# A change to a kernel

A Trainium2 kernel in raw Bass. Each change is traced through the code before it is run; then its result is given, and at the end why.

## The inputs

From the reference program:

~~~python
kernel_name = 'mk_conv_preact_d4_conv_nchw256_3a5a90'
~~~

The reference program's inputs, by name, type and shape:

~~~text
x: float32 [2, 256, 56, 56]
L0_conv_qkv_w: float32 [768, 256]
L0_conv_qkv_b: float32 [768]
L0_conv_proj_w: float32 [256, 256]
L0_conv_proj_b: float32 [256]
L0_conv_relative_bias: float32 [169, 8]
L1_conv_kernel: float32 [4, 4]
L2_conv_cfc: float32 [256, 2]
L2_conv_theta_w: float32 [128, 256]
L2_conv_theta_b: float32 [128]
L2_conv_phi_w: float32 [128, 256]
L2_conv_phi_b: float32 [128]
L2_conv_g_w: float32 [128, 256]
L2_conv_g_b: float32 [128]
L2_conv_out_w: float32 [256, 128]
L2_conv_out_b: float32 [256]
L3_conv_Wq: float32 [128, 256]
L3_conv_Wk: float32 [128, 256]
L3_conv_Wv: float32 [128, 256]
L3_conv_Wo: float32 [256, 128]
L3_conv_base_w: float32 [1, 1]
L3_conv_spline_w: float32 [1, 1, 8]
L3_conv_spline_scaler: float32 [1, 1]
~~~

## The kernel

This version passes the check below. Parts that the changes do not touch are left out, as marked.

~~~python
from contextlib import ExitStack, contextmanager
import numpy as np
import concourse.bass as bass
from concourse import mybir
F32 = mybir.dt.float32
ALU = mybir.AluOpType
ACT = mybir.ActivationFunctionType
AX = mybir.AxisListType
P = 128
B = 2
HALVES = 2
UNITS = B * HALVES
IMG = 56
L = IMG * IMG
CHUNK = 8 * IMG
CHUNKS = L // CHUNK
GN_EPS = 1e-5
WS = 7
GRID = IMG - WS + 1
KEYS = WS * WS
HEADS0 = 8
HD0 = 32
TILE = 2 * IMG
TILES = L // TILE
DY_STEP = 356
DX_STEP = 51
WIN = 4
COLS = (WS + 1) * WS * WIN
# ... lines 29 to 33 left out
PAIR_W = 104
ONEHOT_OFF = 147
BIAS_ROWS = GRID + IMG + 2 * (TILES - 1)
ONEHOT_W = ONEHOT_OFF + BIAS_ROWS + 36
BIAS_ROW = (WS * WIN + 6 * WIN) * HEADS0
# ... lines 39 to 44 left out
SUB = HALF // 4
KNOT_H = 2.4
KNOT_IN, KNOT_OUT = 1.2, 3.6
W_QKV, W_PROJ, W_THETA, W_PHI, W_G, W_OUT, W_Q3, W_K3, W_V3, W_O3, W_BLOCKS = \
# ... lines 49 to 67 left out
def window_mask():
# ... lines 69 to 71 left out
    for t in range(TILES):
        row = 2 * t + p // IMG
        for w in range(WIN):
            place = 2 * t + 50 * (p // IMG) + col - KEYS * w
# ... lines 76 to 95 left out
            def _(sp):
                for s in made:
                    sp.sem_clear(s)
class OnChip:
    pass
def conv_preact_kernel(nc, x, qkv_w, qkv_b, proj_w, proj_b, rel_bias, fir, cfc, theta_w, theta_b,
                       phi_w, phi_b, g_w, g_b, out_w, out_b, wq3, wk3, wv3, wo3, base_w, spline_w,
                       spline_scaler, mask_dram, spline_m, out):
    with ExitStack() as ctx:
        def sb(name, shape):
            return ctx.enter_context(nc.sbuf_tensor(name, shape, F32))
        m = OnChip()
        m.X = sb("X", [P, UNITS, L])
        m.WT = sb("WT", [P, W_BLOCKS, P])
# ... lines 110 to 114 left out
        m.qkvb = sb("qkvb", [P, 6])
        m.pbias = sb("pbias", [P, HALVES])
        m.vbias = sb("vbias", [P, HALVES * P])
# ... lines 118 to 127 left out
        bias_dram = nc.dram_tensor("bias_rows_dram", (BIAS_ROWS, BIAS_ROW), F32, kind="Internal").ap()
# ... lines 129 to 137 left out
def opening(nc, m, a, bias_dram):
    with ExitStack() as st:
        sem = st.enter_context(signals(nc, "load"))
        wnat = st.enter_context(nc.sbuf_tensor("wnat", [P, W_BLOCKS, P], F32))
        turned = [st.enter_context(nc.psum_tensor(f"turned{i}", [P, 4, P], F32)) for i in range(2)]
        sb = lambda name, shape: st.enter_context(nc.sbuf_tensor(name, shape, F32))
# ... lines 144 to 148 left out
        rows = [sb(f"bias_rows{k}", [P, BIAS_ROW]) for k in range(2)]
# ... lines 150 to 158 left out
        with nc.Block() as block:
            @block.sync
            def _(sp):
                sp.dma_start(wnat[:, W_QKV:W_QKV + 12, :].rearrange("p (o i) c -> p o (i c)", o=6),
                             a["qkv_w"].rearrange("(o p) c -> p o c", p=P)).then_inc(qkv_loaded, 16)
                for u in range(UNITS):
                    sp.dma_start(m.X[:, u, :], a["x"][u // 2, (u % 2) * P:(u % 2 + 1) * P].rearrange("c h w -> c (h w)")).then_inc(x_loaded[u], 16)
# ... lines 166 to 170 left out
                for w, at in ((a["out_w"], W_OUT), (a["wo3"], W_O3)):
                    sp.dma_start(wnat[:, at:at + 2, :], w.rearrange("(o p) c -> p o c", p=P)).then_inc(w_loaded, 16)
                for k, (u0, nu) in enumerate(blocks0):
                    sp.wait_ge(copied, k + 1)
                    sp.dma_start(bias_dram[u0:u0 + nu, :], rows[k][0:nu, :]).then_inc(stored, 16)
                sp.wait_ge(stored, 32)
# ... lines 177 to 222 left out
            def _(pe):
                def turn(n):
# ... lines 225 to 235 left out
                for k, (u0, nu) in enumerate(blocks0):
                    def place(s):
                        return m.onehot[:, ONEHOT_OFF + u0 + s:ONEHOT_OFF + u0 + s + nu]
                    for dy in range(WS):
                        for w in range(WIN):
                            at = (dy * WIN + w) * HEADS0
                            pe.matmul(rp[k][0:nu, at:at + HEADS0], place(6 * dy - KEYS * w), m.rb[:, 3, 3, :], start=True, stop=True)
                    for w in range(WIN):
                        for side in range(2):
                            at = (WS * WIN + w * 6 + 3 * side) * HEADS0
# ... lines 246 to 254 left out
            def _(dve):
# ... lines 256 to 259 left out
                def keep(n):
                    dve.wait_ge(w_turned, n + 1)
                    dve.tensor_copy(m.WT[:, 4 * n:4 * n + 4, :], turned[n % 2][:, :, :]).then_inc(w_copied, 1)
# ... lines 263 to 276 left out
                for k, (u0, nu) in enumerate(blocks0):
                    dve.wait_ge(laid_out, k + 1)
                    dve.tensor_copy(rows[k][0:nu, :], rp[k][0:nu, 0:BIAS_ROW]).then_inc(copied, 1)
# ... lines 280 to 295 left out
def group_norm_stats(nc, m, tag):
    with ExitStack() as st:
        sem = st.enter_context(signals(nc, tag))
        sb = lambda name, shape: st.enter_context(nc.sbuf_tensor(name + tag, shape, F32))
# ... lines 300 to 308 left out
        chain, moments, grouped, var_ready, std_ready = (sem(n) for n in ("gn_chain", "gn_moments", "gn_grouped", "gn_var", "gn_std"))
# ... lines 310 to 341 left out
            def _(pe):
                pe.wait_ge(moments, 2)
                pe.matmul(gp[:, :], m.group[:, :], e2[:, :, :].rearrange("p u s -> p (u s)"), start=True, stop=True).then_inc(grouped, 1)
            @block.scalar
            def _(act):
                act.wait_ge(var_ready, 1)
                act.activation(gstd[:, :], geps[:, :], ACT.Sqrt).then_inc(std_ready, 1)
                act.wait_ge(std_ready, 1)
def attention0(nc, m, b, mask_dram, bias_dram):
    scale = float(HD0) ** -0.5
    with ExitStack() as outer:
        keep = lambda name, shape: outer.enter_context(nc.sbuf_tensor(f"{name}_{b}", shape, F32))
        xn = keep("xn0", [P, HALVES, L])
# ... lines 355 to 363 stand in the diff
        sem = st.enter_context(signals(nc, f"p0_{b}"))
        qp = [st.enter_context(nc.psum_tensor(f"qp{i}_{b}", [P, 8, IMG], F32)) for i in range(4)]
        normed, cleared, q_made, q_placed, qb_ready = (sem(n) for n in ("xn_ready", "cleared", "q_made", "q_placed", "qb_ready"))
        with nc.Block() as block:
            @block.vector
            def _(dve):
                u = HALVES * b
                dve.tensor_scalar(xn[:, 0, :], m.X[:, u, :], m.rstd[:, u:u + 1], m.nbias[:, u:u + 1], ALU.mult, ALU.add).then_inc(normed, 1)
                dve.tensor_scalar(qb[:, :], m.qkvb[:, 0:2], scale, None, ALU.mult).then_inc(qb_ready, 1)
                dve.wait_ge(qb_ready, 1)
            @block.gpsimd
            def _(pool):
                pool.memset(Q[:, :, GRID * GRID:PAIR0 + 6], 0.0).then_inc(cleared, 1)
                pool.memset(Q[:, :, CORNER0 - 6:CORNER0], 0.0).then_inc(cleared, 1)
                pool.memset(O[:, :, :], 0.0).then_inc(cleared, 1)
                pool.wait_ge(cleared, 3)
            @block.tensor
            def _(pe):
                pe.wait_ge(normed, HALVES)
                for n in range(HALVES * CHUNKS):
                    k, o = n // HALVES, n % HALVES
                    if n >= 4:
                        pe.wait_ge(q_placed, n - 3)
                    for i in range(HALVES):
                        mm = pe.matmul(qp[n % 4][:, :, :].rearrange("p r c -> p (r c)"), m.WT[:, W_QKV + 2 * o + i, :],
                                       xn[:, i, CHUNK * k:CHUNK * (k + 1)], start=(i == 0), stop=(i == HALVES - 1))
                    mm.then_inc(q_made, 1)
            @block.scalar
            def _(act):
                u = HALVES * b + 1
                act.activation(xn[:, 1, :], m.X[:, u, :], ACT.Identity, bias=m.nbias[:, u:u + 1], scale=m.rstd[:, u:u + 1]).then_inc(normed, 1)
                act.wait_ge(qb_ready, 1)
                act.wait_ge(cleared, 2)
                for n in range(HALVES * CHUNKS):
# ... lines 398 to 400 left out
                    def place(dst, rows, cols):
                        src = qp[n % 4][:, rows[0] - 8 * k:rows[1] - 8 * k, cols[0]:cols[1]]
                        placed[0] = act.activation(dst, src, ACT.Identity, bias=qb[:, o:o + 1], scale=scale)
                    def span(at, rows, row_step, cols):
                        return Q[:, o, at:at + rows * row_step].rearrange("p (r c) -> p r c", c=row_step)[:, :, 0:cols]
                    r0, r1 = max(3, 8 * k), min(53, 8 * k + 8)
                    place(span((r0 - 3) * GRID, r1 - r0, GRID, GRID), (r0, r1), (3, 53))
                    place(span(PAIR0 + 6 * (r0 - 3) + 3, r1 - r0, 6, 3), (r0, r1), (0, 3))
                    place(span(PAIR0 + 6 * (r0 - 2), r1 - r0, 6, 3), (r0, r1), (53, 56))
                    if k == 0:
                        place(span(EXTRA + DX_STEP, 3, DX_STEP, GRID), (0, 3), (3, 53))
                        place(span(CORNER0, 4, 3, 3), (0, 4), (0, 3))
                        place(span(CORNER0 + 12, 4, 3, 3), (0, 4), (53, 56))
                    if k == CHUNKS - 1:
                        place(span(EXTRA + 4 * DX_STEP + BOTTOM_SHIFT, 3, DX_STEP, GRID), (53, 56), (3, 53))
                        place(span(CORNER0 + 24, 4, 3, 3), (52, 56), (0, 3))
# ... lines 417 to 423 stand in the diff
        ps = lambda name, shape: st.enter_context(nc.psum_tensor(f"{name}_{b}", shape, F32))
        xt = [sb(f"xt{r}", [P, HALVES, TILE]) for r in range(2)]
        qt = [sb(f"qt{r}", [P, HALVES, COLS]) for r in range(2)]
        kt = [sb(f"kt{r}", [P, HALVES, TILE]) for r in range(2)]
        vt = [sb(f"vt{r}", [TILE, HALVES * P]) for r in range(2)]
        rows = [sb(f"rows{r}", [TILE, BIAS_ROW]) for r in range(2)]
        mask = [sb(f"mask{r}", [TILE, COLS]) for r in range(2)]
        bias = [sb(f"bias{r}", [TILE, 4, HALVES, COLS]) for r in range(2)]
        A = [sb(f"A{r}", [TILE, 4, HALVES, COLS]) for r in range(2)]
        kvp = [ps(f"kvp{r}", [P, 512]) for r in range(2)]
        scp = ps("scp", [P, 4, 512])
        op = ps("op", [P, 512])
        xt_ready, qt_ready, kv_ready, bias_ready, scores_made, o_made, o_added, bias_zeroed = (
            sem(n) for n in ("xt_ready", "qt_ready", "kv_ready", "bias_ready", "scores_made", "o_made", "o_added", "bias_zeroed"))
# ... lines 438 to 443 stand in the diff
                for k in (1, 2):
                    front(eng, 2 * i + k, k % 2, i + k // 2)
                    back(eng, 2 * i + (k - 1), (k - 1) % 2, i)
            front(eng, TILES - 1, 1, TILES // 2 - 1)
            back(eng, TILES - 2, 0, TILES // 2 - 1)
            back(eng, TILES - 1, 1, TILES // 2 - 1)
        def nothing(eng, t, r, turn):
            pass
        def block_cols(view, t):
            return bass.AP(view.tensor, view.offset + 2 * t, [view.ap[0], [DY_STEP, WS + 1], [DX_STEP, WS], [1, WIN]])
        def fixed_cols(view):
            return view.rearrange("p (y x w) -> p y x w", y=WS + 1, x=WS)
        with nc.Block() as block:
            @block.sync
            def _(sp):
                def load(eng, t, r, turn):
                    eng.wait_ge(bias_ready, t + 1)
                    for q in range(2):
# ... lines 462 to 468 stand in the diff
                    eng.wait_ge(kv_made, t + 1)
                    eng.activation(xt[r][:, :, :], xn[:, :, bass.ds(TILE * t, TILE)], ACT.Copy).then_inc(xt_ready, 1)
                    eng.wait_ge(rows_loaded[r], 32 * (turn + 1))
                    eng.wait_ge(scores_added, t + 1)
                    for h in range(4):
                        for f in range(HALVES):
                            dst = bias[r][:, h, f, 0:WS * WS * WIN].rearrange("p (y x w) -> p y x w", y=WS, x=WS)
                            src = rows[r][:, 0:WS * WIN * HEADS0].rearrange("p (y w e) -> p y w e", y=WS, w=WIN)[:, :, :, 4 * f + h]
                            eng.activation(dst, src.unsqueeze(2).to_broadcast([TILE, WS, WS, WIN]), ACT.Copy)
                    for f in range(HALVES):
                        for w in range(WIN):
                            dst = bias[r][:, :, f, WS * WS * WIN:].rearrange("p h (x w) -> p h x w", w=WIN)[:, :, 1:WS, w]
                            at = WS * WIN * HEADS0 + w * 6 * HEADS0
                            src = rows[r][:, at:at + 6 * HEADS0].rearrange("p (s e) -> p e s", e=HEADS0)[:, 4 * f:4 * f + 4, :]
                            last = eng.activation(dst, src, ACT.Copy)
                    last.then_inc(bias_ready, 1)
# ... lines 485 to 487 left out
            def _(pool):
                def stage(eng, t, r, turn):
                    eng.wait_ge(scores_added, t + 1)
                    for f in range(HALVES):
                        eng.tensor_copy(fixed_cols(qt[r][:, f, :]), block_cols(Q[:, f, :], t)).then_inc(qt_ready, 1)
                def apply_mask(eng, t, r, turn):
                    eng.wait_ge(mask_loaded[r], 16 * (turn + 1))
                    eng.wait_ge(scores_added, t + 3)
                    a = A[r][:, :, :, :].rearrange("p h f c -> p (h f) c")
                    eng.tensor_tensor(a, a, mask[r][:, :].unsqueeze(1).to_broadcast([TILE, 8, COLS]), ALU.mult).then_inc(masked, 1)
                pool.sem_inc(masked, 2)
                for r in range(2):
                    pool.memset(bias[r][:, :, :, WS * WS * WIN:].rearrange("p h f c -> p (h f) c"), 0.0).then_inc(bias_zeroed, 1)
                ramp(pool, stage, apply_mask)
            @block.tensor
            def _(pe):
                def front(eng, t, r, turn):
                    eng.wait_ge(xt_ready, t + 1)
                    eng.wait_ge(kv_ready, 3 * (t + 1))
# ... lines 507 to 513 left out
                    mm.then_inc(kv_made, 1)
                    eng.wait_ge(kv_ready, 3 * (t + 3))
                    eng.wait_ge(qt_ready, HALVES * (t + 1))
                    eng.wait_ge(scores_added, t + 2)
                    for f in range(HALVES):
                        for h in range(4):
                            rows = slice(HD0 * h, HD0 * (h + 1))
                            mm = eng.matmul(scp[0:TILE, h, f * COLS:(f + 1) * COLS], kt[r][rows, f, :], qt[r][rows, f, :], start=True, stop=True)
                    mm.then_inc(scores_made, 1)
                def back(eng, t, r, turn):
                    eng.wait_ge(masked, t + 3)
                    eng.wait_ge(o_added, HALVES * (t + 1))
                    for f in range(HALVES):
                        for h in range(4):
                            rows = slice(HD0 * h, HD0 * (h + 1))
                            mm = eng.matmul(op[rows, f * COLS:(f + 1) * COLS], vt[r][:, f * P + HD0 * h:f * P + HD0 * (h + 1)],
                                            A[r][:, h, f, :], start=True, stop=True)
                    mm.then_inc(o_made, 1)
                pe.sem_inc(kv_made, 2)
                ramp(pe, front, back)
            @block.vector
# ... lines 535 to 540 stand in the diff
                    eng.wait_ge(scores_made, t + 1)
                    eng.wait_ge(bias_ready, t + 3)
                    eng.tensor_tensor(A[r][:, :, :, :].rearrange("p h f c -> p h (f c)"), scp[0:TILE, :, 0:HALVES * COLS],
                                      bias[r][:, :, :, :].rearrange("p h f c -> p h (f c)"), ALU.add).then_inc(scores_added, 1)
                def back(eng, t, r, turn):
                    eng.wait_ge(o_made, t + 1)
                    eng.wait_ge(o_added, HALVES * (t + 1))
                    for f in range(HALVES):
                        dst = block_cols(O[:, f, :], t)
                        eng.tensor_tensor(dst, dst, fixed_cols(op[:, f * COLS:(f + 1) * COLS]), ALU.add).then_inc(o_added, 1)
                dve.sem_inc(kv_ready, 6)
                dve.sem_inc(scores_added, 2)
                dve.sem_inc(o_added, HALVES)
# ... lines 554 to 560 stand in the diff
        ps = lambda name, shape: st.enter_context(nc.psum_tensor(f"{name}_{b}", shape, F32))
# ... lines 562 to 580 stand in the diff
        steps += [[0, 1], [2, 3]]
        corner = lambda s: s >= pairs
# ... lines 583 to 598 stand in the diff
                    pool.memset(rows[:, :, :, :, :].rearrange("p f w h q -> p (f w h q)"), 0.0).then_inc(q_zeroed, 1)
                pool.memset(emask[:, :, :].rearrange("p s q -> p (s q)"), 1.0).then_inc(mask_made, 1)
                pool.wait_ge(mask_made, 1)
                pool.affine_select(out=emask[:, 0, :], in_=emask[:, 0, :], compare_op=ALU.is_ge, fill=0.0, base=KEYS - 1, pattern=[[0, 3]],
                                   channel_multiplier=-1).then_inc(mask_made, 1)
                pool.affine_select(out=emask[:, 1, :], in_=emask[:, 1, :], compare_op=ALU.is_ge, fill=0.0, base=-(IMG - 1), pattern=[[0, 3]],
                                   channel_multiplier=1).then_inc(mask_made, 1)
            @block.scalar
            def _(act):
                def spread_queries():
                    for h in range(4):
                        rows = slice(HD0 * h, HD0 * (h + 1))
                        act.activation(qe[rows, :, :, h, :], Q[rows, :, PAIR0 + 6:PAIR0 + 6 + 6 * WINDOWS].rearrange("p f (n q) -> p f n q", q=6),
# ... lines 612 to 625 stand in the diff
                    act.wait_ge(o_made, s + 1)
# ... lines 627 to 637 stand in the diff
                for side in range(2):
                    at = ONEHOT_OFF - (IMG - 1) * side
                    c0 = 4 - 4 * side
                    mm = pe.matmul(sp_[0][0:PAIR_W, 24 * side:24 * side + 24], m.onehot[:, at:at + PAIR_W], m.rb[:, 3, c0:c0 + 3, :], start=True, stop=True)
                for c in range(4):
                    r0, c0 = 3 * (c // 2), 4 * (c % 2)
# ... lines 644 to 695 stand in the diff
            def _(dve):
                dve.wait_ge(eb_made, 1)
                dve.tensor_copy(ebias[:, :, :, :], sp_[0][0:PAIR_W, 0:48].rearrange("p (q f h) -> p f h q", q=6, f=HALVES)).then_inc(eb_ready, 1)
                for c in range(4):
                    src = sp_[1][0:KEYS, 96 * c:96 * c + 96].rearrange("p (q f h) -> p f h q", q=12, f=HALVES)
# ... lines 701 to 734 stand in the diff
        yp = [st.enter_context(nc.psum_tensor(f"yp{i}_{b}", [P, 512], F32)) for i in range(8)]
        y_made, y_added = sem("y_made"), sem("y_added")
        slots = EXTRA + DX_STEP
        spans = [(500 * k, 500) for k in range(5)] + [(slots, 314), (PAIR0 + 6, 294), (CORNER0, 48)]
        with nc.Block() as block:
            @block.tensor
            def _(pe):
                for n in range(2 * len(spans)):
                    f, (at, w) = n % 2, spans[n // 2]
                    if n >= 8:
                        pe.wait_ge(y_added, n - 7)
                    for i in range(HALVES):
                        mm = pe.matmul(yp[n % 8][:, 0:w], m.WT[:, W_PROJ + 2 * f + i, :], O[:, i, at:at + w], start=(i == 0), stop=(i == 1))
                    mm.then_inc(y_made, 1)
            @block.vector
            def _(dve):
                for n in range(2 * len(spans)):
# ... lines 752 to 755 left out
                    last = [None]
# ... lines 757 to 772 left out
                    last[0].then_inc(y_added, 1)
                dve.wait_ge(y_added, 2 * len(spans))
def blur1(nc, m):
# ... lines 776 to 780 left out
    with ExitStack() as st:
        sem = st.enter_context(signals(nc, "blur"))
# ... lines 783 to 785 left out
        cleared, padded, tapped, diag_ready, pe_summed, added = (
            sem(n) for n in ("pad_cleared", "padded", "tapped", "diag_ready", "pe_summed", "unit_added"))
        with nc.Block() as block:
            @block.gpsimd
            def _(pool):
                for r in range(2):
                    pool.memset(pad[r][:, :, :], 0.0).then_inc(cleared, 1)
            @block.scalar
            def _(act):
                for u in range(UNITS):
                    act.wait_ge(cleared, u % 2 + 1)
                    if u >= 2:
                        act.wait_ge(added, CHUNKS * (u - 1))
                    act.activation(pad[u % 2][:, PAD:PAD + IMG, PAD:PAD + IMG], m.X[:, u, :].rearrange("p (r c) -> p r c", c=IMG),
                                   ACT.Identity, bias=m.nbias[:, u:u + 1], scale=m.rstd[:, u:u + 1]).then_inc(padded, 1)
            @block.tensor
            def _(pe):
                pe.wait_ge(diag_ready, TAPS_PE)
                for u in range(UNITS):
                    pe.wait_ge(padded, u + 1)
                    for k in range(CHUNKS):
                        if u:
                            pe.wait_ge(added, CHUNKS * (u - 1) + k + 1)
                        for j, (a, b) in enumerate(places[:TAPS_PE]):
                            mm = pe.matmul(sums[k][:, 0:CHUNK], diag[j][:, :], pad[u % 2][:, a + 8 * k:a + 8 * (k + 1), b:b + IMG],
                                           start=(j == 0), stop=(j == TAPS_PE - 1))
                        mm.then_inc(pe_summed, 1)
# ... lines 813 to 852 left out
def attention2(nc, m):
    with ExitStack() as outer:
        keep = lambda name, shape: outer.enter_context(nc.sbuf_tensor(name, shape, F32))
# ... lines 856 to 866 left out
def channel_gate2(nc, m, gate_scale, gate_bias):
    with ExitStack() as st:
        sb = lambda name: st.enter_context(nc.sbuf_tensor(name, [P, UNITS], F32))
        mean, scaled, std, z, ez, r2, z0 = (sb("cg_" + n) for n in ("mean", "scaled", "std", "z", "ez", "r2", "z0"))
        sem = st.enter_context(signals(nc, "gate"))
        chain, var_ready, std_ready, z_ready, exp_ready = (sem(n) for n in ("chain", "var_ready", "std_ready", "z_ready", "exp_ready"))
# ... lines 873 to 876 left out
        with nc.Block() as block:
            @block.vector
            def _(dve):
# ... lines 880 to 888 left out
                dve.tensor_scalar(scaled[:, :], scaled[:, :], float(L) / (L - 1), 1e-5, ALU.mult, ALU.add).then_inc(var_ready, 1)
# ... lines 890 to 899 left out
            def _(act):
                act.wait_ge(var_ready, 1)
                act.activation(std[:, :], scaled[:, :], ACT.Sqrt).then_inc(std_ready, 1)
                act.wait_ge(z_ready, 1)
                act.activation(ez[:, :], z[:, :], ACT.Exp, scale=-1.0).then_inc(exp_ready, 1)
def project2(nc, m, b, theta, phi, gT, gate_scale, gate_bias):
    with ExitStack() as st:
        pp = [st.enter_context(nc.psum_tensor(f"pp{i}_{b}", [P, 512], F32)) for i in range(8)]
        sem = st.enter_context(signals(nc, f"p2_{b}"))
        s = st.enter_context(nc.sbuf_tensor(f"gated_{b}", [P, HALVES, L], F32))
        gated, made, kept_a, kept_v, with_s = (sem(n) for n in ("gated", "made", "kept_a", "kept_v", "with_s"))
        JOBS = 3 * CHUNKS
        with nc.Block() as block:
            @block.gpsimd
            def _(pool):
                pool.wait_ge(gated, HALVES)
                pool.memset(gT[0:P - TAIL2, KEY_TILES2 - 1, :], 0.0).then_inc(with_s, 1)
                for f in range(HALVES):
                    X = m.X[:, HALVES * b + f, :]
                    pool.tensor_tensor(X, X, s[:, f, :], ALU.add).then_inc(with_s, 1)
                pool.wait_ge(with_s, HALVES + 1)
            @block.vector
            def _(dve):
                for f in range(HALVES):
                    u = HALVES * b + f
                    dve.tensor_scalar(s[:, f, :], m.X[:, u, :], gate_scale[:, u:u + 1], gate_bias[:, u:u + 1], ALU.mult, ALU.add).then_inc(gated, 1)
                for k in range(CHUNKS):
                    low, tiles = (0, 4) if k < CHUNKS - 1 else (P - TAIL2, 1)
                    dve.wait_ge(made, 3 * k + 3)
                    dve.tensor_tensor(gT[low:P, 4 * k:4 * k + tiles, :], pp[(3 * k + 2) % 8][low:P, 0:P * tiles].rearrange("p (j c) -> p j c", j=tiles),
                                      m.gbias[low:P, :].unsqueeze(1).to_broadcast([P - low, tiles, P]), ALU.add).then_inc(kept_v, 1)
                dve.wait_ge(kept_v, CHUNKS)
            @block.scalar
            def _(act):
                for k in range(CHUNKS):
                    for j, dst in enumerate((theta, phi)):
                        act.wait_ge(made, 3 * k + j + 1)
                        act.activation(dst[:, CHUNK * k:CHUNK * (k + 1)], pp[(3 * k + j) % 8][:, 0:CHUNK], ACT.Identity, bias=m.bias2[:, j:j + 1]).then_inc(kept_a, 1)
                act.wait_ge(kept_a, 2 * CHUNKS)
            @block.tensor
            def _(pe):
                pe.wait_ge(gated, HALVES)
                for n in range(JOBS):
# ... lines 943 to 954 left out
                    else:
                        for q in range(4 if k < CHUNKS - 1 else 1):
                            at = min(P * (4 * k + q), L - P)
# ... lines 958 to 961 left out
def softmax2(nc, m, b, theta, phi, gT, nl):
# ... lines 963 to 970 left out
    with ExitStack() as st:
        sem = st.enter_context(signals(nc, f"a2_{b}"))
        sb = lambda name, shape: st.enter_context(nc.sbuf_tensor(f"a2_{name}_{b}", shape, F32))
        ps = lambda name, shape: st.enter_context(nc.psum_tensor(f"a2_{name}_{b}", shape, F32))
# ... lines 975 to 988 left out
        q_ready, s_made, s_copied, max_step, max_ready, exp_done, turned, copied_v, copied_a, pv_done, inv_ready, ones_set, spread_kept, share_made, shares_spread, o_placed = (
# ... lines 990 to 997 left out
        with nc.Block() as block:
            @block.gpsimd
            def _(pool):
                def stage_q(eng, u, r):
                    eng.wait_ge(s_made, 8 * (u + 1))
                    if halves(u) == 2:
                        eng.tensor_copy(q[r][:, :], theta[:, bass.ds(PAIR2 * u, PAIR2)]).then_inc(q_ready, 1)
                    else:
                        eng.tensor_copy(q[r][:, 0:P], theta[:, L - P:L]).then_inc(q_ready, 1)
                pool.memset(ones[:, :], 1.0).then_inc(ones_set, 1)
                pipeline(pool, TURNS2, [(stage_q, 0)])
            @block.tensor
            def _(pe):
                def scores(eng, u, r):
                    eng.wait_ge(q_ready, u + 1)
                    for h in range(halves(u)):
                        for g in range(4):
                            eng.wait_ge(s_copied, 8 * u + 4 * h + g + 1)
                            for j in range(2):
                                at = SUB2 * (2 * g + j)
                                mm = eng.matmul(scp[g % 2][:, j, 0:SUB2], q[r][:, P * h:P * (h + 1)], phi[:, at:at + SUB2], start=True, stop=True)
                            mm.then_inc(s_made, 1)
# ... lines 1020 to 1048 left out
            def _(dve):
# ... lines 1050 to 1067 left out
                def keep_spread(eng, u, r):
# ... lines 1069 to 1072 left out
                    place = nl[:, bass.ds(PAIR2 * u, PAIR2)] if halves(u) == 2 else nl[:, L - P:L]
# ... lines 1074 to 1092 left out
def project_out2(nc, m, b, nl):
    with ExitStack() as st:
        yp = [st.enter_context(nc.psum_tensor(f"y2p{i}_{b}", [P, 512], F32)) for i in range(8)]
        sem = st.enter_context(signals(nc, f"y2_{b}"))
# ... lines 1097 to 1099 left out
            def _(pe):
                for n in range(HALVES * CHUNKS):
                    f, k = n // CHUNKS, n % CHUNKS
                    if n >= 8:
                        pe.wait_ge(added, n - 7)
                    pe.matmul(yp[n % 8][:, 0:CHUNK], m.WT[:, W_OUT + f, :], nl[:, CHUNK * k:CHUNK * (k + 1)], start=True, stop=True).then_inc(made, 1)
            @block.vector
            def _(dve):
                for n in range(HALVES * CHUNKS):
                    f, k = n // CHUNKS, n % CHUNKS
                    dve.wait_ge(made, n + 1)
                    X = m.X[:, HALVES * b + f, CHUNK * k:CHUNK * (k + 1)]
                    dve.scalar_tensor_tensor(X, yp[n % 8][:, 0:CHUNK], m.bias2[:, 2 + f:3 + f], X, ALU.add, ALU.add).then_inc(added, 1)
                dve.wait_ge(added, HALVES * CHUNKS)
VW = 2 * HD3
# ... lines 1115 to 1147 left out
def attention3(nc, m, out):
    with ExitStack() as outer:
        keep = lambda name, shape: outer.enter_context(nc.sbuf_tensor(name, shape, F32))
        dram = lambda name, shape: nc.dram_tensor(name, shape, F32, kind="Internal").ap()
# ... lines 1152 to 1155 left out
        k.steps = [keep(f"diag_d{j + 1}", [P, P]) for j in range(2)]
# ... lines 1157 to 1159 left out
        k.v_dram = [dram(f"v3_dram{b}", (P, KEY_TILES3, 2 * V1)) for b in range(B)]
# ... lines 1161 to 1164 left out
def spline_constants3(nc, m, k):
    c = k.c
    with ExitStack() as st:
        prod = st.enter_context(nc.sbuf_tensor("sc_prod", [P, 8, 8], F32))
        scaled = st.enter_context(nc.sbuf_tensor("sc_scaled", [P, 8], F32))
        sem = st.enter_context(signals(nc, "sc"))
# ... lines 1171 to 1187 left out
def project3(nc, m, b, k3):
    scale = 1.0 / float(np.sqrt(HD3))
    with ExitStack() as st:
        sb = lambda name, shape: st.enter_context(nc.sbuf_tensor(f"{name}_{b}", shape, F32))
        xn = sb("xn3", [P, HALVES, L])
        Q, K = sb("Q3", [P, L]), sb("K3", [P, L])
        V = sb("V3", [P, KEY_TILES3, 2, V1])
        pp = [st.enter_context(nc.psum_tensor(f"p3p{i}_{b}", [P, 512], F32)) for i in range(8)]
        sem = st.enter_context(signals(nc, f"p3_{b}"))
        normed, made, kept_a, kept_v, ones_set, stored = (sem(n) for n in ("normed", "made", "kept_a", "kept_v", "ones_set", "stored"))
        JOBS = 3 * CHUNKS
        with nc.Block() as block:
            @block.gpsimd
            def _(pool):
                last = KEY_TILES3 - 1
                pool.memset(V[:, 0:last, :, VW:V1], 1.0).then_inc(ones_set, 1)
                pool.wait_ge(ones_set, 1)
                pool.memset(V[P - TAIL3:P, last, :, VW:V1], 1.0).then_inc(ones_set, 1)
                pool.wait_ge(ones_set, 2)
                pool.memset(V[0:P - TAIL3, last, :, :], 0.0).then_inc(ones_set, 1)
# ... lines 1208 to 1221 left out
            def _(dve):
                for f in range(HALVES):
                    u = HALVES * b + f
                    dve.tensor_scalar(xn[:, f, :], m.X[:, u, :], m.rstd[:, u:u + 1], m.nbias[:, u:u + 1], ALU.mult, ALU.add).then_inc(normed, 1)
                for k in range(CHUNKS):
                    dve.wait_ge(made, 3 * k + 3)
                    low, n = (0, 4) if k < CHUNKS3 - 1 else (P - TAIL3, 1)
                    dve.tensor_copy(V[low:P, 4 * k:4 * k + n, :, 0:VW],
                                    pp[(3 * k + 2) % 8][low:P, 0:P * n].rearrange("p (j h c) -> p j h c", j=n, h=2)).then_inc(kept_v, 1)
                dve.wait_ge(kept_v, CHUNKS)
            @block.scalar
            def _(act):
                for k in range(CHUNKS):
                    for j, dst in enumerate((Q, K)):
                        act.wait_ge(made, 3 * k + j + 1)
                        act.activation(dst[:, CHUNK * k:CHUNK * (k + 1)], pp[(3 * k + j) % 8][:, 0:CHUNK], ACT.Copy, scale=(scale, 1.0)[j]).then_inc(kept_a, 1)
                act.wait_ge(kept_a, 2 * CHUNKS)
            @block.tensor
            def _(pe):
                pe.wait_ge(normed, HALVES)
                for n in range(JOBS):
# ... lines 1243 to 1254 left out
                    else:
                        for q, tile in enumerate(tiles3(k)):
                            at = first_key3(tile)
# ... lines 1258 to 1261 left out
def kan_attention3(nc, m, k3, out):
    QUART = L // 4
    c, half_base, linear, steps = k3.c, k3.half_base, k3.linear, k3.steps
    with ExitStack() as st:
        sem = st.enter_context(signals(nc, "a3"))
        sb = lambda name, shape: st.enter_context(nc.sbuf_tensor(f"a3_{name}", shape, F32))
        ps = lambda name, shape: st.enter_context(nc.psum_tensor(f"a3_{name}", shape, F32))
        K = [sb(f"K{r}", [P, 4, SUB]) for r in range(2)]
# ... lines 1270 to 1286 left out
        scp = ps("scores", [P, 2, 512])
# ... lines 1288 to 1301 left out
        with nc.Block() as block:
            @block.sync
            def _(sp):
                def load_pair(p):
                    bb, pair = p // 2, p % 2
                    rows = k3.k_dram[bb][VW * pair:VW * (pair + 1), :].rearrange("p (g j c) -> p g j c", g=4, j=2)
# ... lines 1308 to 1559 left out
                def place(eng, t, r, p):
                    eng.wait_ge(inverted, t + 1)
                    eng.wait_ge(heads_folded, t + 1)
                    for h in range(2):
                        rows, cols = slice(QT3 * h, QT3 * (h + 1)), slice(HD3 * h, HD3 * (h + 1))
                        eng.activation(by_query[rows, cols], op[rows, cols], ACT.Copy, scale=rinv[rows, :]).then_inc(placed, 1)
# ... lines 1566 to 1607 left out
~~~

## The check

Each version is built for the chip and then run in the instruction-level simulator with its race detector on. The run must end, and the outputs must be finite and agree with the reference within bounds. A version can fail by a data race, a semaphore race, a deadlock, NaN or inf, wrong values, a read of memory that it has not written, or a refusal by the build. The simulator fills memory that was never written with NaN and refuses most reads of bytes that still belong to an earlier tile.

## Change 1, to the kernel above

~~~diff
--- before.py
+++ after.py
@@ -355,9 +355,10 @@
         Q = keep("Q0", [P, HALVES, QCOLS])
         O = keep("O0", [P, HALVES, QCOLS])
         qb = keep("qb0", [P, HALVES])
+        v_dram = nc.dram_tensor(f"v0_dram{b}", (L, HALVES * P), F32, kind="Internal").ap()
         project_queries0(nc, m, b, xn, Q, O, qb, scale)
-        row_pairs0(nc, m, b, xn, Q, O, mask_dram, bias_dram)
-        border0(nc, m, b, xn, Q, O)
+        row_pairs0(nc, m, b, xn, Q, O, mask_dram, bias_dram, v_dram)
+        border0(nc, m, b, xn, Q, O, v_dram)
         project_out0(nc, m, b, O)
 def project_queries0(nc, m, b, xn, Q, O, qb, scale):
     with ExitStack() as st:
@@ -417,7 +418,7 @@
                         place(span(CORNER0 + 36, 4, 3, 3), (52, 56), (53, 56))
                     placed[0].then_inc(q_placed, 1)
                 act.wait_ge(q_placed, HALVES * CHUNKS)
-def row_pairs0(nc, m, b, xn, Q, O, mask_dram, bias_dram):
+def row_pairs0(nc, m, b, xn, Q, O, mask_dram, bias_dram, v_dram):
     with ExitStack() as st:
         sem = st.enter_context(signals(nc, f"a0_{b}"))
         sb = lambda name, shape: st.enter_context(nc.sbuf_tensor(f"{name}_{b}", shape, F32))
@@ -438,6 +439,7 @@
         rows_loaded = [sem(f"rows_loaded{r}") for r in range(2)]
         mask_loaded = [sem(f"mask_loaded{r}") for r in range(2)]
         kv_made, scores_added, masked = (sem(n) for n in ("kv_made", "scores_added", "masked"))
+        kv_saved = [sem(f"kv_saved{r}") for r in range(2)]
         def ramp(eng, front, back):
             front(eng, 0, 0, 0)
             with eng.Fori(0, (TILES - 2) // 2) as i:
@@ -462,7 +464,15 @@
                         eng.dma_start(rows[r][q * IMG:(q + 1) * IMG, :], bias_dram[bass.ds(2 * t + GRID * q, IMG), :]).then_inc(rows_loaded[r], 16)
                     eng.wait_ge(masked, t + 1)
                     eng.dma_start(mask[r][:, :], mask_dram[bass.ds(t, 1)].rearrange("t p c -> p (t c)")).then_inc(mask_loaded[r], 16)
-                ramp(sp, load, nothing)
+                def save(eng, t, r, turn):
+                    eng.wait_ge(kv_ready, 3 * (t + 3))
+                    eng.dma_start(xn[:, :, bass.ds(TILE * t, TILE)], kt[r][:, :, :]).then_inc(kv_saved[r], 16)
+                    eng.dma_start(v_dram[bass.ds(TILE * t, TILE), :], vt[r][:, :]).then_inc(kv_saved[r], 16)
+                for r in range(2):
+                    sp.sem_inc(kv_saved[r], 32)
+                ramp(sp, load, save)
+                for r in range(2):
+                    sp.wait_ge(kv_saved[r], 32 * (TILES // 2 + 1))
             @block.scalar
             def _(act):
                 def stage(eng, t, r, turn):
@@ -535,6 +545,7 @@
             def _(dve):
                 def front(eng, t, r, turn):
                     eng.wait_ge(kv_made, t + 3)
+                    eng.wait_ge(kv_saved[r], 32 * (turn + 1))
                     for f in range(HALVES):
                         eng.tensor_scalar(kt[r][:, f, :], kvp[r][:, f * TILE:(f + 1) * TILE], m.qkvb[:, 2 + f:3 + f], None, ALU.add).then_inc(kv_ready, 1)
                     eng.tensor_tensor(vt[r][:, :], kvp[r][0:TILE, 2 * TILE:2 * TILE + 2 * P], m.vbias[0:TILE, :], ALU.add).then_inc(kv_ready, 1)
@@ -554,7 +565,8 @@
                 dve.sem_inc(bias_ready, 2)
                 ramp(dve, front, back)
                 dve.wait_ge(o_added, HALVES * (TILES + 1))
-def border0(nc, m, b, xn, Q, O):
+VALUES0 = 10
+def border0(nc, m, b, K, Q, O, v_dram):
     with ExitStack() as st:
         sem = st.enter_context(signals(nc, f"a0_{b}"))
         sb = lambda name, shape: st.enter_context(nc.sbuf_tensor(f"{name}_{b}", shape, F32))
@@ -562,19 +574,17 @@
         WINDOWS = WS * WS
         qe = sb("qe", [P, HALVES, WINDOWS, 4, 6])
         qc = sb("qc", [P, HALVES, 4, 4, 12])
-        ke = [sb(f"ke{r}", [P, HALVES, 2, PAIR_W]) for r in range(2)]
-        ve = [sb(f"ve{r}", [PAIR_W, 2, HALVES * P]) for r in range(2)]
-        ae = [sb(f"ae{r}", [PAIR_W, 2, HALVES, 48]) for r in range(2)]
+        ve = [sb(f"ve{r}", [PAIR_W, 2, HALVES * P]) for r in range(VALUES0)]
+        ae = [sb(f"ae{r}", [PAIR_W, 2, HALVES, 48]) for r in range(3)]
         emask = sb("emask", [PAIR_W, 2, 3])
         ebias = sb("ebias", [PAIR_W, HALVES, 4, 6])
         cbias = sb("cbias", [KEYS, 4, HALVES, 4, 12])
-        kp = [ps(f"kpe{r}", [P, 512]) for r in range(2)]
-        vp = [ps(f"vpe{r}", [P, 2, HALVES * P]) for r in range(2)]
-        sp_ = [ps(f"spe{r}", [P, 512]) for r in range(2)]
-        op = [ps(f"ope{r}", [P, 512]) for r in range(2)]
-        q_zeroed, eb_made, eb_ready, mask_made, qe_ready, k_made, v_made, ke_ready, ve_ready, s_made, s_taken, a_ready, o_made, o_placed = (
-            sem("e_" + n) for n in ("q_zeroed", "eb_made", "eb_ready", "mask_made", "qe_ready", "k_made", "v_made", "ke_ready",
-                                    "ve_ready", "s_made", "s_taken", "a_ready", "o_made", "o_placed"))
+        sp_ = [ps(f"spe{r}", [P, 512]) for r in range(3)]
+        op = [ps(f"ope{r}", [P, 512]) for r in range(3)]
+        q_zeroed, eb_made, eb_ready, mask_made, qe_ready, s_made, s_taken, a_ready, o_made, o_placed = (
+            sem("e_" + n) for n in ("q_zeroed", "eb_made", "eb_ready", "mask_made", "qe_ready",
+                                    "s_made", "s_taken", "a_ready", "o_made", "o_placed"))
+        v_loaded = [sem(f"e_v_loaded{r}") for r in range(VALUES0)]
         first_pixel = lambda j: 48 * IMG + 1 - 6 * IMG * (j // WS) - (IMG - 1) * (j % WS)
         steps = [[j for j in (2 * k, 2 * k + 1) if j < WINDOWS] for k in range(WINDOWS // 2 + 1)]
         pairs = len(steps)
@@ -583,16 +593,20 @@
         width = lambda s: KEYS if corner(s) else PAIR_W
         queries = lambda s: 12 if corner(s) else 6
         pixel = lambda s, n: CORNER_PIX[steps[s][n]] if corner(s) else first_pixel(steps[s][n])
-        slot = lambda s, n: n if corner(s) else len(steps[s]) - 1 - n
-        def keys(s, i):
-            at = [pixel(s, n) for n in range(len(steps[s]))]
-            low = min(at)
-            view = xn[:, i, low:low + 1]
-            return bass.AP(view.tensor, view.offset, [view.ap[0], [max(at) - low, len(at)], [1, width(s)]])
-        k_bank = lambda s, f: kp[s % 2][:, 2 * PAIR_W * f:2 * PAIR_W * f + len(steps[s]) * width(s)]
-        o_bank = lambda s: op[s % 2][:, 0:HALVES * len(steps[s]) * queries(s)].rearrange("p (f w q) -> p f w q", f=HALVES, q=queries(s))
-        s_bank = lambda s: sp_[s % 2][0:width(s), 0:len(steps[s]) * HALVES * 4 * queries(s)].rearrange("p (w f q) -> p w f q", f=HALVES, q=4 * queries(s))
+        o_bank = lambda s: op[s % 3][:, 0:HALVES * len(steps[s]) * queries(s)].rearrange("p (f w q) -> p f w q", f=HALVES, q=queries(s))
+        s_bank = lambda s: sp_[s % 3][0:width(s), 0:len(steps[s]) * HALVES * 4 * queries(s)].rearrange("p (w f q) -> p w f q", f=HALVES, q=4 * queries(s))
         with nc.Block() as block:
+            @block.sync
+            def _(sp):
+                for s in range(len(steps)):
+                    r = s % VALUES0
+                    if s >= VALUES0:
+                        sp.wait_ge(o_made, s - VALUES0 + 1)
+                    for n in range(len(steps[s])):
+                        at = pixel(s, n)
+                        sp.dma_start(ve[r][0:width(s), n, :], v_dram[at:at + width(s), :]).then_inc(v_loaded[r], 16 * (3 - len(steps[s])))
+                for r in range(VALUES0):
+                    sp.wait_ge(v_loaded[r], 32 * len(range(r, len(steps), VALUES0)))
             @block.gpsimd
             def _(pool):
                 for rows in (qe, qc):
@@ -612,14 +626,6 @@
                                        ACT.Copy).then_inc(qe_ready, 1)
                         act.activation(qc[rows, :, :, h, :], Q[rows, :, CORNER0:CORNER0 + 48].rearrange("p f (n q) -> p f n q", n=4),
                                        ACT.Copy).then_inc(qe_ready, 1)
-                def keep_k(s):
-                    act.wait_ge(k_made, s + 1)
-                    if s >= 2:
-                        act.wait_ge(s_made, s - 1)
-                    for f in range(HALVES):
-                        last = act.activation(ke[s % 2][:, f, :, :].rearrange("p w k -> p (w k)")[:, 0:len(steps[s]) * width(s)], k_bank(s, f),
-                                              ACT.Identity, bias=m.qkvb[:, 2 + f:3 + f])
-                    last.then_inc(ke_ready, 1)
                 def place(s):
                     nq, j = queries(s), steps[s][0]
                     at = CORNER0 + nq * j if corner(s) else PAIR0 + 6 + nq * j
@@ -627,11 +633,8 @@
                     act.activation(O[:, :, at:at + nq * len(steps[s])], o_bank(s).rearrange("p f w q -> p f (w q)"), ACT.Copy).then_inc(o_placed, 1)
                 act.wait_ge(q_zeroed, 2)
                 spread_queries()
-                for s in range(len(steps) + 2):
-                    if s < len(steps):
-                        keep_k(s)
-                    if s >= 2:
-                        place(s - 2)
+                for s in range(len(steps)):
+                    place(s)
                 act.wait_ge(o_placed, len(steps))
             @block.tensor
             def _(pe):
@@ -644,52 +647,33 @@
                     mm = pe.matmul(sp_[1][0:KEYS, 96 * c:96 * c + 96], m.onehot[:, ONEHOT_OFF:ONEHOT_OFF + KEYS],
                                    m.rb[:, r0:r0 + 4, c0:c0 + 3, :].rearrange("k a b h -> k a (b h)"), start=True, stop=True)
                 mm.then_inc(eb_made, 1)
-                def keys_values(s):
-                    if s >= 2:
-                        pe.wait_ge(ke_ready, s - 1)
-                        pe.wait_ge(ve_ready, s - 1)
-                    for f in range(HALVES):
-                        for i in range(HALVES):
-                            mm = pe.matmul(k_bank(s, f).rearrange("p (w k) -> p w k", k=width(s)), m.WT[:, W_QKV + 2 * (2 + f) + i, :], keys(s, i),
-                                           start=(i == 0), stop=(i == HALVES - 1))
-                    mm.then_inc(k_made, 1)
-                    for n in range(len(steps[s])):
-                        at = pixel(s, n)
-                        for i in range(HALVES):
-                            mm = pe.matmul(vp[s % 2][0:width(s), n, :], xn[:, i, at:at + width(s)], m.WT[:, W_QKV + 8 + i:W_QKV + 12:2, :],
-                                           start=(i == 0), stop=(i == HALVES - 1))
-                    mm.then_inc(v_made, 1)
                 def scores(s):
                     if s == 0:
                         pe.wait_ge(eb_ready, 5)
                         pe.wait_ge(qe_ready, 8)
-                    pe.wait_ge(ke_ready, s + 1)
-                    if s >= 2:
-                        pe.wait_ge(s_taken, s - 1)
+                    if s >= 3:
+                        pe.wait_ge(s_taken, s - 2)
                     for n, j in enumerate(steps[s]):
                         for f in range(HALVES):
-                            at = slot(s, n) * width(s)
-                            k = ke[s % 2][:, f, :, :].rearrange("p w k -> p (w k)")[:, at:at + width(s)]
-                            mm = pe.matmul(s_bank(s)[:, n, f, :], k, (qc if corner(s) else qe)[:, f, j, :, :].rearrange("p h q -> p (h q)"), start=True, stop=True)
+                            at = pixel(s, n)
+                            mm = pe.matmul(s_bank(s)[:, n, f, :], K[:, f, at:at + width(s)], (qc if corner(s) else qe)[:, f, j, :, :].rearrange("p h q -> p (h q)"), start=True, stop=True)
                     mm.then_inc(s_made, 1)
                 def outputs(s):
-                    pe.wait_ge(ve_ready, s + 1)
+                    pe.wait_ge(v_loaded[s % VALUES0], 32 * (s // VALUES0 + 1))
                     pe.wait_ge(a_ready, s + 1)
-                    if s >= 2:
-                        pe.wait_ge(o_placed, s - 1)
+                    if s >= 3:
+                        pe.wait_ge(o_placed, s - 2)
                     nq = queries(s)
                     for n in range(len(steps[s])):
                         for f in range(HALVES):
                             for h in range(4):
                                 rows = slice(HD0 * h, HD0 * (h + 1))
-                                mm = pe.matmul(o_bank(s)[rows, f, n, :], ve[s % 2][0:width(s), n, f * P + HD0 * h:f * P + HD0 * (h + 1)],
-                                               ae[s % 2][0:width(s), n, f, nq * h:nq * (h + 1)], start=True, stop=True)
+                                mm = pe.matmul(o_bank(s)[rows, f, n, :], ve[s % VALUES0][0:width(s), n, f * P + HD0 * h:f * P + HD0 * (h + 1)],
+                                               ae[s % 3][0:width(s), n, f, nq * h:nq * (h + 1)], start=True, stop=True)
                     mm.then_inc(o_made, 1)
                 for s in range(len(steps) + 2):
                     if s < len(steps):
-                        keys_values(s)
-                    if 1 <= s <= len(steps):
-                        scores(s - 1)
+                        scores(s)
                     if s >= 2:
                         outputs(s - 2)
             @block.vector
@@ -701,34 +685,26 @@
                     dve.tensor_copy(cbias[:, c, :, :, :], src).then_inc(eb_ready, 1)
                 dve.wait_ge(eb_ready, 5)
                 dve.wait_ge(mask_made, 3)
-                def keep_v(s):
-                    n, w = len(steps[s]), width(s)
-                    dve.wait_ge(v_made, s + 1)
-                    if s >= 2:
-                        dve.wait_ge(o_made, s - 1)
-                    dve.tensor_tensor(ve[s % 2][0:w, 0:n, :], vp[s % 2][0:w, 0:n, :], m.vbias[0:w, :].unsqueeze(1).to_broadcast([w, n, HALVES * P]),
-                                      ALU.add).then_inc(ve_ready, 1)
                 def add_bias(s):
                     n = len(steps[s])
                     dve.wait_ge(s_made, s + 1)
+                    if s >= 3:
+                        dve.wait_ge(o_made, s - 2)
                     if corner(s):
                         c = steps[s][0]
-                        dve.tensor_tensor(ae[s % 2][0:KEYS, :, :, :], s_bank(s),
+                        dve.tensor_tensor(ae[s % 3][0:KEYS, :, :, :], s_bank(s),
                                           cbias[:, c:c + 2, :, :, :].rearrange("p c f h q -> p c f (h q)"), ALU.add).then_inc(a_ready, 1)
                         dve.sem_inc(s_taken, 1)
                         return
-                    a = ae[s % 2][:, 0:n, :, 0:24]
+                    a = ae[s % 3][:, 0:n, :, 0:24]
                     dve.tensor_tensor(a.rearrange("p w f (h q) -> p (w f) h q", q=6), s_bank(s).rearrange("p w f (h q) -> p (w f) h q", q=6),
                                       emask[:, :, :].rearrange("p s q -> p (s q)").unsqueeze(1).unsqueeze(1).to_broadcast([PAIR_W, n * HALVES, 4, 6]),
                                       ALU.mult).then_inc(s_taken, 1)
                     dve.wait_ge(s_taken, s + 1)
                     dve.tensor_tensor(a, a, ebias[:, :, :, :].rearrange("p f h q -> p f (h q)").unsqueeze(1).to_broadcast([PAIR_W, n, HALVES, 24]),
                                       ALU.add).then_inc(a_ready, 1)
-                for s in range(len(steps) + 1):
-                    if s < len(steps):
-                        keep_v(s)
-                    if s >= 1:
-                        add_bias(s - 1)
+                for s in range(len(steps)):
+                    add_bias(s)
 def project_out0(nc, m, b, O):
     with ExitStack() as st:
         sem = st.enter_context(signals(nc, f"p0_{b}"))
~~~

### Trace

1. The hunks in order.
- attention0: new DRAM tensor `v0_dram{b}` of (L, 256), passed to `row_pairs0` and `border0`; `xn` becomes `K` in `border0`.
- row_pairs0 signature and semaphores: two new `kv_saved[r]`.
- row_pairs0 sync: new `save` writes `xn` columns from `kt[r]` and `v_dram` rows from `vt[r]`; `kv_saved[r]` seeded with 32; final waits.
- row_pairs0 vector: `front` gains a wait on `kv_saved[r]`.
- border0 storage: `ke`, `kp`, `vp` go; `ve` grows to 10 slots, `ae` to 3, `sp_` and `op` to 3 banks each; `v_loaded[10]` added and six semaphores dropped (`k_made`, `v_made`, `ke_ready`, `ve_ready` with their waits).
- border0 sync: new loader of `ve` from `v_dram`.
- border0 scalar, tensor, vector: `keep_k`, `keys_values`, `keep_v` removed; slot indices become `s % 3` and `s % VALUES0`.

2. Constants. L = 3136, TILE = 112, TILES = 28. The loop of `ramp` has i from 0 to 12; turns run 0 to 13 for each r, so each r gets 14 fronts and 14 backs. Semaphores are declared inside the function and cleared by `signals`.

3. Does `save` read `kt` and `vt` after they are written? `dve.sem_inc(kv_ready, 6)` seeds 6 and each front adds 3 (two for `kt`, one for `vt`). After front t the value is 3t + 9, which is `3 * (t + 3)`. Save(0) waits for 9, save(13) for 48, save(27) for 90. Each is met only with all three writes of front t complete. Closed.

4. Can the write into `xn` overtake the read of those columns? Scalar reads `xn[:, :, bass.ds(TILE * t, TILE)]` and increments `xt_ready`; tensor waits `xt_ready >= t + 1` before the projections that increment `kv_made`; vector waits `kv_made, t + 3`, writes `kt`, and `kv_ready` releases `save`. The read of tile t precedes the write of tile t. Scalar staging tile t+1 at the same time touches the next 112 columns, which are disjoint. Nothing printed in row_pairs0 reads tile t of `xn` a second time.

5. Can vector overwrite `kt[r]` under the DMA? The new wait is `kv_saved[r] >= 32 * (turn + 1)`. Turn 0 needs 32, which is the seed. Front(2) has r = 0, k = 2, i = 0, turn 1, and needs 64: seed plus both DMAs of save(0). Save(2) cannot add before front(2), since it waits for `kv_ready` 15. So the two DMAs sharing the semaphore are always awaited by their full sum, and no later DMA can fill the count. That meets the Trainium skill's DMA page, which warns that two in-flight DMAs on one semaphore may satisfy a wait early.

6. The seed itself: `sp.sem_inc(kv_saved[r], 32)` makes a DMA semaphore nonzero before its first DMA. The same DMA page advises that a DMA semaphore be 0 at first DMA use. Does arithmetic break? No: all waits count from 32 and are multiples of 16, and the seed precedes the save on the same queue with a chain through vector between them. Whether a builder check objects is not shown by any printed line. This remains a small residual risk.

7. Deadlock with save behind load on sync? The order is load(0), load(1), save(0), load(2), save(1). Load(1) waits for `bias_ready` 2 and `masked` 2, both seeded. Front(2) of vector needs save(0), which stands behind load(0) and load(1) only. In general front(t+1) needs save(t-1), which stands behind load(t), which needs `bias_ready` of tile t-2 and `masked` of tile t-2. Vector itself runs back(t-1) before front(t+1), which already implies mask(t-2) and bias(t-2). For t = 27, load(27) needs tile 25's mask; save(26) and save(27) follow with no further loads. The final wait is 32 * 15 = 480, and 32 + 14 * 32 = 480. Closed.

8. Are the saved contents what border0 wants? `kt` is half f of K plus `qkvb[:, 2 + f]`, the bias that `keep_k` used. `vt` is V plus `vbias` with pixels on partitions and 256 columns, the layout of the old `ve`. 28 tiles of 112 rows write all 3136 pixels, so no row of `v_dram` and no column of `K` is unwritten. The final waits on sync precede the end of the Block, so border0 starts with everything landed.

9. Key indexing. Formerly `keys` stored ascending pixels and `slot` undid the descending order for pairs. Now `K[:, f, at:at + width(s)]` uses `pixel(s, n)` directly. j = 0 gives 2689, ending at 2793; j = 48 gives 343. Both are inside L. `CORNER_PIX` is left out, but the old code read the same pixels. Values agree.

10. The `ve` loader. There are 25 pair steps (the last is [48]) plus 2 corner steps, 27 in all. Two-window steps add 16 + 16; s = 24 adds `16 * (3 - 1)` = 32 from one DMA. Is 32 legal? The DMA page says that for a larger multiple of 16 the sequencer adds the excess, so 32 still means everything landed. Slot 4 serves s = 4, 14, 24 and reaches 32, 64, 96. Outputs(24) waits for 32 * 3 = 96. Final waits: r = 0..6 get 96, r = 7..9 get 64. All agree.

11. Reuse of `ve`: at s = 10 sync waits `o_made >= 1`, so outputs(0) has read slot 0; at s = 26 it waits for 17, so outputs(16) has read slot 6. Matmuls complete in program order by the TensorE page, so the increment on the last matmul covers the step. No load for s + 10 can add to `v_loaded[r]` before outputs(s) passed its wait.

12. Three-deep rotation. Scores(3) writes `sp_[0]` and waits `s_taken >= 1`, add_bias(0)'s read. Scores(26) waits for 24, so add_bias(23) is done. The early `dve.sem_inc(s_taken, 1)` of the corner steps comes at s = 25 and 26, too late for any waiter. Add_bias(3) waits `o_made >= 1` before `ae[0]`; s = 26 waits for 24. Outputs(3) waits `o_placed >= 1` before `op[0]`. `sp_[0]` and `sp_[1]` hold the bias products first; scores(0) waits `eb_ready` 5, and scores(1) follows it on tensor. No collision.

13. Progress in border0: tensor runs scores(0), scores(1), scores(2), outputs(0), scores(3), outputs(1). Scores(3) needs add_bias(0) only; add_bias(3) needs outputs(0), issued earlier; outputs(3) needs place(0). Scalar places in order. The tail runs outputs(25), outputs(26). Neither a cycle nor a missing producer appears.

14. Space. PSUM: six 2 KiB banks. SBUF of border0: `ve` 20480, `ae` 2304, `qe` 9408, `qc` 1536, `cbias` 1536, others 216, total 35480 bytes per partition. Row_pairs0 under the same outer tiles uses 43008 (`bias` and `A` 14336 each, the rest 14336). It fits where that already fits.

15. Weighing. The riskiest new access is the DMA write of `kt` into `xn` while the pipeline still runs; `eng.wait_ge(kv_ready, 3 * (t + 3))` orders it after the staging read, and `eng.wait_ge(kv_saved[r], 32 * (turn + 1))` guards the source. What remains is builder tolerance of a seeded DMA semaphore and of an increment of 32. The forecast is a pass.

Verdict before the run: it passes the check (chance of passing: 85 in 100).

### Result

The version passed the check.

## Why change 1 passed

A near version failed with a semaphore race:

~~~text
SemaphoreRace: DVE (I-1042) waits for semaphore $140 kv_saved_a0_0 >= 96, which can be met by SP (I-577) (incremented it to 80), SP (I-582) (incremented it to 96) and also by SP (I-615) (incremented it to 112), SP (I-620) (incremented it to 128): on hardware the wait may pass after either.
~~~

From that version to this one:

~~~diff
--- before.py
+++ after.py
@@ -439,5 +439,6 @@
         rows_loaded = [sem(f"rows_loaded{r}") for r in range(2)]
         mask_loaded = [sem(f"mask_loaded{r}") for r in range(2)]
-        kv_made, scores_added, masked, kv_saved = (sem(n) for n in ("kv_made", "scores_added", "masked", "kv_saved"))
+        kv_made, scores_added, masked = (sem(n) for n in ("kv_made", "scores_added", "masked"))
+        kv_saved = [sem(f"kv_saved{r}") for r in range(2)]
         def ramp(eng, front, back):
             front(eng, 0, 0, 0)
@@ -466,9 +467,11 @@
                 def save(eng, t, r, turn):
                     eng.wait_ge(kv_ready, 3 * (t + 3))
-                    eng.dma_start(xn[:, :, bass.ds(TILE * t, TILE)], kt[r][:, :, :]).then_inc(kv_saved, 16)
-                    eng.dma_start(v_dram[bass.ds(TILE * t, TILE), :], vt[r][:, :]).then_inc(kv_saved, 16)
-                sp.sem_inc(kv_saved, 64)
+                    eng.dma_start(xn[:, :, bass.ds(TILE * t, TILE)], kt[r][:, :, :]).then_inc(kv_saved[r], 16)
+                    eng.dma_start(v_dram[bass.ds(TILE * t, TILE), :], vt[r][:, :]).then_inc(kv_saved[r], 16)
+                for r in range(2):
+                    sp.sem_inc(kv_saved[r], 32)
                 ramp(sp, load, save)
-                sp.wait_ge(kv_saved, 32 * (TILES + 2))
+                for r in range(2):
+                    sp.wait_ge(kv_saved[r], 32 * (TILES // 2 + 1))
             @block.scalar
             def _(act):
@@ -543,5 +546,5 @@
                 def front(eng, t, r, turn):
                     eng.wait_ge(kv_made, t + 3)
-                    eng.wait_ge(kv_saved, 32 * (t + 1))
+                    eng.wait_ge(kv_saved[r], 32 * (turn + 1))
                     for f in range(HALVES):
                         eng.tensor_scalar(kt[r][:, f, :], kvp[r][:, f * TILE:(f + 1) * TILE], m.qkvb[:, 2 + f:3 + f], None, ALU.add).then_inc(kv_ready, 1)
~~~

The change could most easily have broken at vector's reuse of `kt[r]` and `vt[r]` while `save`'s two DMAs still read them. `eng.wait_ge(kv_saved[r], 32 * (turn + 1))` keeps that right because each slot has its own semaphore. Front(2) needs 64 on `kv_saved[0]`: the seed 32 plus both 16s of save(0). The next adder on that semaphore is save(2), which waits `kv_ready` 15 and so for front(2) itself.

The near version had one `kv_saved`, seeded with 64, and front(t) waited for `32 * (t + 1)`. The message's wait for 96 on DVE I-1042 matches front(2). By their values, SP I-577 and I-582 (80, 96) are likely save(0), and I-615 and I-620 (112, 128) likely save(1). Save(1) needs `kv_ready` 12, reached by front(1), whose wait for 64 the seed alone meets. Save(1)'s increments could therefore stand in for save(0)'s, and `kt[0]` could be overwritten while still being read.

The fault is in the message, and the DMA page of the Trainium skill states the rule that avoids it: one semaphore per in-flight slot, not one per stream. The near version's outcome on a chip is not run.

The trace in hindsight. The forecast was right. Step 5 decided it: it showed that the next adder on `kv_saved[0]`, save(2), cannot count towards front(2)'s wait. In the near version save(2) was held back in the same way, but the next adder on the one `kv_saved` was save(1), which could count.

Step 1 is false in "six semaphores dropped": the old list has 14 names and the new one 10, so four go, the four that it names itself. Nothing rested on that count. These numbers recount correctly: 480 for the final wait, 343 for the last window, 96 and 64 for the loader, 35480 and 43008 bytes.

The pass settles for the checker step 6's doubt about the seeded DMA semaphore and step 10's increment of 32; for a chip both stay not run. Step 9 rests partly on `CORNER_PIX`, which is left out.

To carry over. When a change adds DMAs that read a double-buffered tile, check that the semaphore guarding each slot's reuse cannot be raised by the other slot's DMAs still in flight, unless those increments are ordered after the wait or after the increments that it counts; one semaphore per slot, waited to its full sum, closes it here.
